# A change to a kernel

A Trainium2 kernel in raw Bass. Each change is traced through the code before it is run; then its result is given, and at the end why.

## The inputs

From the reference program:

~~~python
kernel_name = 'mk_gnn_preln_d1_gnn_r8_954763'
_drawn_inputs = setup_inputs
def setup_inputs(seed: int=0):
    np.random.seed(seed)
    _w = jnp.asarray
    def _rec_inputs():
        import jax
        import jax.numpy as jnp
        _gk = jax.random.key(seed)
        x = -0.000202 + 1 * jax.random.normal(jax.random.fold_in(_gk, 1), (12500, 128), jnp.float32)
        src = jax.random.randint(jax.random.fold_in(_gk, 2), (400000,), 0, 12500, jnp.int32)
        dst = jax.random.randint(jax.random.fold_in(_gk, 3), (400000,), 0, 12500, jnp.int32)
        _o = jnp.argsort(dst, stable=True)
        src = src[_o]
        dst = dst[_o]
        return (x, src, dst)
    x, src, dst = _rec_inputs()
    def _L0_gnn_setup():
        import jax, jax.numpy as jnp
        import numpy as np
        N_NODES = 6250
        N_EDGES = 100000
        DIM = 128
        BN_EPS = 1e-05
        key = jax.random.key(seed)
        ks = jax.random.split(key, 12)
        d = DIM
        s = 1.0 / np.sqrt(d)
        x = jax.random.normal(ks[0], (N_NODES, d), dtype=jnp.float32)
        edge_index = jax.random.randint(ks[1], (2, N_EDGES), 0, N_NODES, dtype=jnp.int64)
        W_msg = jax.random.uniform(ks[2], (d, d), jnp.float32, -s, s)
        b_msg = jax.random.uniform(ks[3], (d,), jnp.float32, -s, s)
        sa = 1.0 / np.sqrt(2 * d)
        W_att = jax.random.uniform(ks[4], (2 * d, 1), jnp.float32, -sa, sa)
        b_att = jax.random.uniform(ks[5], (1,), jnp.float32, -sa, sa)
        W_ih = jax.random.uniform(ks[6], (3 * d, d), jnp.float32, -s, s)
        b_ih = jax.random.uniform(ks[7], (3 * d,), jnp.float32, -s, s)
        W_hh = jax.random.uniform(ks[8], (3 * d, d), jnp.float32, -s, s)
        b_hh = jax.random.uniform(ks[9], (3 * d,), jnp.float32, -s, s)
        gamma = jnp.ones((d,), jnp.float32)
        beta = jnp.zeros((d,), jnp.float32)
        return {'x': x, 'edge_index': edge_index, 'W_msg': W_msg, 'b_msg': b_msg, 'W_att': W_att, 'b_att': b_att, 'W_ih': W_ih, 'b_ih': b_ih, 'W_hh': W_hh, 'b_hh': b_hh, 'gamma': gamma, 'beta': beta}
    _L0_gnn_all = _L0_gnn_setup()
    _L0_gnn_in = {k: v for k, v in _L0_gnn_all.items() if k in ('W_msg', 'b_msg', 'W_att', 'b_att', 'W_ih', 'b_ih', 'W_hh', 'b_hh', 'gamma', 'beta')}
    del _L0_gnn_all
    return {'x': x, 'src': src, 'dst': dst, 'L0_gnn_W_msg': _L0_gnn_in['W_msg'], 'L0_gnn_b_msg': _L0_gnn_in['b_msg'], 'L0_gnn_W_att': _L0_gnn_in['W_att'], 'L0_gnn_b_att': _L0_gnn_in['b_att'], 'L0_gnn_W_ih': _L0_gnn_in['W_ih'], 'L0_gnn_b_ih': _L0_gnn_in['b_ih'], 'L0_gnn_W_hh': _L0_gnn_in['W_hh'], 'L0_gnn_b_hh': _L0_gnn_in['b_hh'], 'L0_gnn_gamma': _L0_gnn_in['gamma'], 'L0_gnn_beta': _L0_gnn_in['beta']}
def setup_inputs(seed=0):
    import zlib
    import numpy as np
    out = dict(_drawn_inputs(seed))
    spreads = {'L0_gnn_gamma': (1.0, 0.2), 'L0_gnn_beta': (0.0, 0.1)}
    factors = {'L0_gnn_b_ih': 4.688, 'L0_gnn_b_hh': 4.889}
    for name, (base, spread) in spreads.items():
        noise = np.random.default_rng([zlib.crc32(name.encode()), seed]).standard_normal(out[name].shape)
        drawn = base * np.exp(spread * noise) if base else spread * noise
        out[name] = jnp.asarray(drawn.astype(out[name].dtype))
    for name, factor in factors.items():
        out[name] = (out[name] * factor).astype(out[name].dtype)
    return out
~~~

## The kernel

This version passes the check below. Parts that the changes do not touch are left out, as marked.

~~~python
from contextlib import ExitStack
import concourse.bass as bass
from concourse import mybir
F32 = mybir.dt.float32
I32 = mybir.dt.int32
U32 = mybir.dt.uint32
ALU = mybir.AluOpType
ACT = mybir.ActivationFunctionType
AX_X = mybir.AxisListType.X
ENGINE = mybir.EngineType
P = 128
SLOTS = 16
RING = 4
LAG = 2
CHUNK = 512
TPC = CHUNK // P
PER_TURN = 4
EPS = 1e-5
BOUNDED = "node ids and counts of blocks: 0 to the number of nodes by their definition"
def up(n, m):
    return -(-n // m) * m
def tiles_of(width):
    return [(j, min(P, width - j * P)) for j in range(-(-width // P))]
def earlier(turn, j, k):
    return (j - k, turn + 1) if j >= k else (j - k + SLOTS, turn)
def buffer_free(turn, j):
    if j + 1 >= RING:
        return turn * SLOTS + (j + 1 - RING)
    return 0 if isinstance(turn, int) else turn * SLOTS - (RING - 1 - j)
def uses(turn, b, ring):
    return turn * (PER_TURN // ring) + b // ring
def back(turn, b, k):
    return (turn, b - k) if b >= k else (turn - 1, b - k + PER_TURN)
def wait_reuse(engine, semaphore, times):
    if not (isinstance(times, int) and times == 0):
        engine.wait_ge(semaphore, times)
def gnn_program(nc, x, src, dst, W_msg, b_msg, W_att, b_att, W_ih, b_ih, W_hh, b_hh, gamma, beta, out):
    NODES, D = x.shape
    EDGES = src.shape[0]
    assert D == P and EDGES % P == 0
    TILES = EDGES // P
    ROWS = next(r for r in range(P, 0, -1) if TILES % r == 0)
    COLS = TILES // ROWS
    STEPS = up(TILES, SLOTS)
    TURNS = STEPS // SLOTS
    EXTRA = up((NODES - 1) // P, SLOTS)
    EXTRA_TURNS = EXTRA // SLOTS
    assert EXTRA <= P and 0 < TILES % SLOTS
    RAW = TURNS // 2
    WHOLE = TILES // SLOTS
    ROW = D + 1
    PAD = NODES + P
    CHUNKS = -(-NODES // CHUNK)
    LAST = NODES - (CHUNKS - 1) * CHUNK
    FULL_TURNS = (CHUNKS - 1) // PER_TURN
    assert PER_TURN * PER_TURN == SLOTS and TURNS % 2 == 0 and PER_TURN * (CHUNKS - 1) < RAW <= PER_TURN * CHUNKS
    assert (CHUNKS - 1) % PER_TURN == 0 and FULL_TURNS > 2
    assert COLS == CHUNKS
    BLOCKS = -(-NODES // P)
    LAST_BLOCK = NODES - (BLOCKS - 1) * P
    table = nc.dram_tensor("node_table", (NODES, ROW), F32, kind="Internal").ap()
    hT_dram = nc.dram_tensor("hT_spill", (P, NODES), F32, kind="Internal").ap()
    early_x_dram = nc.dram_tensor("early_x", (RAW * P, D), F32, kind="Internal").ap()
    early_rows_dram = nc.dram_tensor("early_rows", (RAW * P, ROW), F32, kind="Internal").ap()
    ex_starts_dram = nc.dram_tensor("extra_starts", (EXTRA, 1), I32, kind="Internal").ap()
    def early_of(c):
        return RAW - c * PER_TURN if isinstance(c, int) and c == CHUNKS - 1 else PER_TURN
    def width_of(c):
        return LAST if isinstance(c, int) and c == CHUNKS - 1 else CHUNK
    with ExitStack() as ctx:
        def sb(name, shape, dt=F32):
            return ctx.enter_context(nc.sbuf_tensor(name, shape, dt))
        def sem(name):
            return ctx.enter_context(nc.semaphore(name))
        def sems(name, n):
            return [sem(f"{name}{i}") for i in range(n)]
        ident = sb("ident", [P, P])
        ones = sb("ones", [P, P])
        before = sb("before", [P, P])
# ... lines 80 to 129 left out
        gate_ring = sb("gate_ring", [P, RING, P])
# ... lines 131 to 148 left out
        ps = ctx.enter_context(nc.psum_tensor("ps", [P, 8, 512], F32))
        def ps_rows(b, j):
            return ps[:, 2 + 2 * b + j // 2, (j % 2) * 256:(j % 2) * 256 + ROW]
        def ps_slot(j):
            return ps[:, j % RING, 0:P]
        R_SUM, Z_SUM, I_N, H_N = (slice(g * P, (g + 1) * P) for g in range(4))
# ... lines 155 to 188 left out
        idx_ready = sems("idx_ready", SLOTS // RING)
        gathered = sems("gathered", SLOTS)
        summed = sems("summed", SLOTS)
        gates_ready = sem("gates_ready")
        masks_ready = sem("masks_ready")
        steps_added = sem("steps_added")
# ... lines 195 to 224 left out
        ex_idx_first = sem("ex_idx_first")
        h_loaded = sem("h_loaded")
        block_free = sem("block_free")
        gru_summed = sem("gru_summed")
        r_done = sem("r_done")
        z_gate_done = sem("z_gate_done")
        gru_line = sem("gru_line")
        u_done = sem("u_done")
        n_done = sem("n_done")
        agg_complete = sem("agg_complete")
        x_back = sem("x_back")
        bn_line = sem("bn_line")
        bn_std = sem("bn_std")
        y_done = sems("y_done", 2)
        y_turned = sems("y_turned", 2)
        o_done = sems("o_done", 4)
        o_stored = sems("o_stored", 4)
        HALF = SLOTS // 2
        def window_starts(turn, j, engine):
            _, values = nc.values_load_multi_w_load_instructions(
                starts_all[0:1, bass.ds(turn * SLOTS + j, HALF)], engines=[engine],
                min_val=0, max_val=NODES, skip_runtime_bounds_check_because=BOUNDED)
            return list(values)
        def complete_blocks(turn, engine):
            _, (complete,) = nc.values_load_multi_w_load_instructions(
                complete_all[0:1, bass.ds(turn, 1)], engines=[engine], min_val=0, max_val=NODES,
                skip_runtime_bounds_check_because=BOUNDED)
            return complete
        def any_extra(eng, engine):
            _, (total,) = nc.values_load_multi_w_load_instructions(
                more_all[0:1, 0:1], engines=[engine], min_val=0, max_val=EXTRA,
                skip_runtime_bounds_check_because=BOUNDED)
            register = eng.alloc_register(f"extra_steps_{engine.name}")
            eng.reg_mov(register, total)
            return eng.If_ne(register, 0)
        block = ctx.enter_context(nc.Block())
        @block.sync
        def _(sp):
            def load_x(turn, b):
                c = PER_TURN * turn + b
                wait_reuse(sp, z_done[b], turn)
                if width_of(c) == CHUNK:
                    sp.dma_start(xbuf[:, b, :, :], x[bass.ds(c * CHUNK, CHUNK), :].rearrange("(t p) d -> p t d", p=P)
                                 ).then_inc(x_loaded[b], 16)
                else:
                    for j, n in tiles_of(LAST):
                        sp.dma_start(xbuf[0:n, b, j, :], x[c * CHUNK + j * P:c * CHUNK + j * P + n, :]
                                     ).then_inc(x_loaded[b], 16)
            def load_edges(turn, b):
                c = PER_TURN * turn + b
                done = uses(turn, b, 2) - 1
                for made in (src_made, dst_made):
                    wait_reuse(sp, made[b % 2], max(done, 0) if isinstance(turn, int) else done)
                for i, edges in enumerate((src, dst)):
                    sp.dma_start(edge_int[:, b, i, :], edges.rearrange("(p c e) -> p c e", c=COLS, e=P)[
                        :, bass.ds(c, 1), :].rearrange("p o e -> p (o e)")).then_inc(edges_loaded[b], 16)
            def store_h(turn, b):
                c = PER_TURN * turn + b
                sp.wait_ge(h_done[b % 2], uses(turn, b, 2) + 1)
                sp.dma_start(hT_dram[:, bass.ds(c * CHUNK, width_of(c))], hbuf[:, b % 2, 0:width_of(c)]
                             ).then_inc(h_stored[b % 2], 16)
            def store_early(turn, b):
                c = PER_TURN * turn + b
                n = early_of(c)
                sp.wait_ge(early_gathered[b], 16 * (PER_TURN * turn + n))
                sp.dma_start(early_x_dram[bass.ds(c * PER_TURN * P, n * P), :].rearrange("(t p) d -> p t d", p=P),
                             row_ring[:, b * PER_TURN:b * PER_TURN + n, 0:D]).then_inc(early_stored[b], 16)
            def store_rows(turn, b):
                c = PER_TURN * turn + b
                sp.wait_ge(rows_done[b % 2], uses(turn, b, 2) + 1)
                if width_of(c) == CHUNK:
                    sp.dma_start(table[bass.ds(c * CHUNK, CHUNK), :].rearrange("(t p) d -> p t d", p=P),
                                 rows_out[:, b % 2, :, :]).then_inc(table_stored[b % 2], 16)
                else:
                    for j, n in tiles_of(LAST):
                        sp.dma_start(table[c * CHUNK + j * P:c * CHUNK + j * P + n, :],
                                     rows_out[0:n, b % 2, j, :]).then_inc(table_stored[b % 2], 16)
# ... lines 302 to 315 left out
            sp.dma_start(ex_int[0:WHOLE - RAW, 0, :], src[0:WHOLE * SLOTS * P].rearrange("(t s e) -> t s e", s=SLOTS, e=P)[
                RAW:WHOLE, SLOTS - 1, :]).then_inc(early_src_loaded, 16)
            for b in range(3):
                if b:
# ... lines 320 to 360 left out
            def load_x_again(c, n):
                sp.dma_start(x_again[0:n, bass.ds(c, 1), :].rearrange("p o d -> p (o d)"),
                             x[bass.ds(c * P, n), :]).then_inc(x_back, 16)
# ... lines 364 to 373 left out
            def store_out(turn, b):
                c = PER_TURN * turn + b
                sp.wait_ge(o_done[b], turn + 1)
                if width_of(c) == CHUNK:
                    sp.dma_start(out[bass.ds(c * CHUNK, CHUNK), :].rearrange("(t p) d -> p t d", p=P),
                                 xbuf[:, b, :, :]).then_inc(o_stored[b], 16)
                else:
                    for j, n in tiles_of(LAST):
                        sp.dma_start(out[c * CHUNK + j * P:c * CHUNK + j * P + n, :], xbuf[0:n, b, j, :]
                                     ).then_inc(o_stored[b], 16)
# ... lines 384 to 391 left out
        def _(pool):
# ... lines 393 to 397 left out
            nc.gpsimd.iota(lane_p[:, :], [[0, 1]], base=0, channel_multiplier=1,
                           allow_small_or_imprecise_dtypes=True).then_inc(consts_made, 1)
            pool.wait_ge(consts_made, 5)
            nc.gpsimd.affine_select(out=ident[:, :], in_=ones[:, :], compare_op=ALU.is_equal, fill=0.0, base=0,
                                    pattern=[[1, P]], channel_multiplier=-1).then_inc(consts_made, 1)
            nc.gpsimd.affine_select(out=before[:, :], in_=ones[:, :], compare_op=ALU.is_gt, fill=0.0, base=0,
                                    pattern=[[1, P]], channel_multiplier=-1).then_inc(consts_made, 1)
            nc.gpsimd.memset(src_cols[:, TILES:], 0.0).then_inc(consts_made, 1)
            nc.gpsimd.memset(dst_cols[:, TILES:], -1.0).then_inc(consts_made, 1)
            nc.gpsimd.memset(starts_all[:, TILES:], NODES).then_inc(consts_made, 1)
            nc.gpsimd.memset(ex_f[0:RAW, 0, :], 0.0).then_inc(consts_made, 1)
            def gather_early(turn, b):
                c = PER_TURN * turn + b
                pool.wait_ge(early_idx_ready, c + 1)
                wait_reuse(pool, early_stored[b], 16 * turn)
                pool.sem_inc(waits_passed, 1)
                for i in range(b * PER_TURN, b * PER_TURN + early_of(c)):
                    nc.gpsimd.indirect_dma_start(
                        row_ring[:, i, 0:D], None, x,
                        bass.IndirectOffsetOnAxis(ap=idx_ring[:, i:i + 1], axis=0)).then_inc(early_gathered[b], 16)
            for b in range(PER_TURN):
                gather_early(0, b)
            with pool.Fori(1, FULL_TURNS) as turn:
                for b in range(PER_TURN):
                    gather_early(turn, b)
            gather_early(FULL_TURNS, 0)
            last_stores = 16 * (CHUNKS // 2 + len(tiles_of(LAST)))
            def gather(j):
                nc.gpsimd.indirect_dma_start(
                    row_ring[:, j, :], None, table,
                    bass.IndirectOffsetOnAxis(ap=idx_ring[:, j:j + 1], axis=0)).then_inc(gathered[j], 16)
            def steps(turn, slots):
                for j in range(slots):
                    pool.wait_ge(table_stored[0], last_stores)
                    pool.wait_ge(idx_ready[j // RING], turn)
                    pool.wait_ge(summed[j], turn)
                    gather(j)
            pool.wait_ge(table_stored[0], last_stores)
            pool.wait_ge(table_stored[1], 16 * (CHUNKS // 2))
            for b in range(PER_TURN):
                pool.wait_ge(early_stored[b], 16 * (FULL_TURNS + (b == 0)))
            for j in range(SLOTS):
                pool.wait_ge(idx_first, 1)
                gather(j)
            with pool.Fori(1, RAW) as turn:
                steps(turn, SLOTS)
            with pool.Fori(RAW, TURNS) as turn:
                steps(turn, SLOTS - 1)
            pool.wait_ge(more_totalled, 2)
            with any_extra(pool, ENGINE.Pool):
                pool.wait_ge(ex_idx_made, 1)
                for i, edges in enumerate((src, dst)):
                    nc.gpsimd.indirect_dma_start(
                        ex_int[0:EXTRA, i, :], None, edges.rearrange("(t e) -> t e", e=P),
                        bass.IndirectOffsetOnAxis(ap=ex_idx[0:EXTRA, :], axis=0)).then_inc(ex_gathered, 16)
                pool.wait_ge(ex_idx_first, 1)
                with pool.Fori(TURNS, TURNS + EXTRA_TURNS) as turn:
                    steps(turn, SLOTS)
        @block.scalar
        def _(act):
            def iteration(turn, b):
                c = PER_TURN * turn + b
                known = isinstance(turn, int)
                r = b % 2
                if not known or c < CHUNKS:
                    n = early_of(c)
                    wait_reuse(act, early_gathered[b], 16 * PER_TURN * turn)
                    nc.scalar.copy(idx_ring[:, b * PER_TURN:b * PER_TURN + n],
                                   early_cols[:, bass.ds(c * PER_TURN, n)]).then_inc(early_idx_ready, 1)
                if not known or 0 <= c - 2 < CHUNKS:
                    w = width_of(c - 2)
                    act.wait_ge(z_turned[r], uses(turn, b, 2))
                    if not known or c >= 4:
                        act.wait_ge(h_stored[r], 16 * (uses(turn, b, 2) - 1))
                        act.wait_ge(rows_summed[r], uses(turn, b, 2) - 1)
                    nc.scalar.activation(hbuf[:, r, 0:w], ps[:, r, 0:w], ACT.Relu).then_inc(h_done[r], 1)
                if not known or 0 <= c - 3 < CHUNKS:
                    d, w = c - 3, width_of(c - 3)
                    act.wait_ge(score_summed, d + 1)
                    nc.scalar.activation(dst_score[:, bass.ds(d * CHUNK, w)], ps[:, 6, 0:w], ACT.Identity,
                                         bias=b_att_all[:, 0:1]).then_inc(score_done, 1)
                if not known or 0 <= c - 2 < CHUNKS:
                    d = c - 2
                    act.wait_ge(edges_turned, d + 1)
                    for i, cols in enumerate((src_cols, dst_cols)):
                        last = nc.scalar.copy(cols[:, 0:TILES].rearrange("e (p c) -> e c p", c=COLS)[:, bass.ds(d, 1), :],
                                              ps[:, 7, i * P:i * P + ROWS].unsqueeze(1))
                    last.then_inc(edges_kept, 1)
                if not known or c < CHUNKS:
                    act.wait_ge(edges_loaded[b], 32 * (turn + 1))
                    wait_reuse(act, edges_turned, max(c - 1, 0) if known else c - 1)
                    nc.scalar.copy(edge_f[:, r, 0, :], edge_int[:, b, 0, :]).then_inc(src_made[r], 1)
                    n = len(tiles_of(width_of(c)))
# ... lines 491 to 515 left out
            for b in range(PER_TURN):
                act.wait_ge(early_gathered[b], 16 * (PER_TURN * FULL_TURNS + (early_of(CHUNKS - 1) if b == 0 else 0)))
            nc.scalar.copy(idx_ring[:, :], src_cols[:, 0:SLOTS]).then_inc(idx_first, 1)
            act.wait_ge(complete_made, 1)
            act.wait_ge(score_done, CHUNKS + 1)
            def gate(turn, j, start, landed, times):
                act.wait_ge(landed, 16 * times)
                if j % RING == RING - 1:
                    first = j + 1 - RING
                    nc.scalar.copy(idx_ring[:, first:j + 1], src_cols[:, bass.ds((turn + 1) * SLOTS + first, RING)]
                                   ).then_inc(idx_ready[j // RING], 1)
                wait_reuse(act, masks_ready, buffer_free(turn, j))
                nc.scalar.activation(gate_ring[:, j % RING, :], dst_score[:, bass.ds(start, P)], ACT.Sigmoid,
                                     bias=row_ring[:, j, D:ROW]).then_inc(gates_ready, 1)
            def gru_rz(c, w):
                act.wait_ge(gru_summed, c + 1)
                nc.scalar.activation(r_blk[:, 0:w], ps[:, 7, R_SUM][:, 0:w], ACT.Sigmoid, bias=b_rz[:, 0:1]
                                     ).then_inc(r_done, 1)
                nc.scalar.activation(z_blk[:, 0:w], ps[:, 7, Z_SUM][:, 0:w], ACT.Sigmoid, bias=b_rz[:, 1:2]
                                     ).then_inc(z_gate_done, 1)
            def gru_n(c, w):
                act.wait_ge(u_done, c + 1)
                nc.scalar.activation(n_blk[:, 0:w], t_blk[:, 0:w], ACT.Tanh, bias=b_gates[:, 2:3]).then_inc(n_done, 1)
# ... lines 539 to 541 left out
            def early_load(turn):
                wait_reuse(act, early_z_done, turn)
                act.dma_start(early_x[:, :], early_x_dram[bass.ds(turn * P, P), :]).then_inc(early_loaded, 16)
            def early_store(turn):
                act.wait_ge(early_rows_done, turn + 1)
                act.dma_start(early_rows_dram[bass.ds(turn * P, P), :], early_out[:, :]
                              ).then_inc(early_rows_stored, 16)
            def first_half(turn):
                starts = []
                complete = None if isinstance(turn, int) else complete_blocks(turn, ENGINE.Activation)
                for j in range(SLOTS):
                    if j % HALF == 0:
                        starts += window_starts(turn, j, ENGINE.Activation)
                    gate(turn, j, starts[j], gathered[j], turn + 1)
                    if j == 1 and not isinstance(turn, int):
                        early_store(turn - 1)
                    if j == 0:
                        early_load(turn)
                    if j == 8:
                        act.wait_ge(early_mv_done, turn + 1)
                        nc.scalar.activation(early_std[:, :], early_mv[:, 1:2], ACT.Sqrt, bias=eps[:, 0:1]
                                             ).then_inc(early_std_done, 1)
                    if j == 12:
                        act.wait_ge(early_turned, turn + 1)
                        nc.scalar.activation(early_h[:, :], ps[:, 4, 0:P], ACT.Relu).then_inc(early_h_done, 1)
                    if complete is not None:
                        gru_at(j, complete)
            def second_half(turn):
                starts = []
                complete = complete_blocks(turn, ENGINE.Activation)
                for j in range(SLOTS):
                    if j % HALF == 0:
                        starts += window_starts(turn, j, ENGINE.Activation)
                    if j < SLOTS - 1:
                        gate(turn, j, starts[j], gathered[j], turn + 1)
                    else:
                        gate(turn, j, starts[j], early_rows_loaded, turn - (RAW - 1))
                    if j == 3:
                        act.wait_ge(summed[SLOTS - 1], turn)
                        act.dma_start(row_ring[:, SLOTS - 1, :], early_rows_dram[bass.ds((turn - RAW) * P, P), :]
                                      ).then_inc(early_rows_loaded, 16)
                    gru_at(j, complete)
            def gru_at(j, complete):
                if j == SLOTS // 2 - 2:
                    with act.If_lt(blocks_through, complete):
                        gru_rz(act.snap(blocks_through, min_val=0, max_val=BLOCKS - 2), P)
                if j == SLOTS // 2 + 2:
                    with act.If_lt(blocks_through, complete):
                        gru_n(act.snap(blocks_through, min_val=0, max_val=BLOCKS - 2), P)
                        act.reg_add(blocks_through, blocks_through, 1)
            first_half(0)
            with act.Fori(1, RAW) as turn:
                first_half(turn)
            early_store(RAW - 1)
            act.wait_ge(early_rows_stored, 16 * RAW)
            with act.Fori(RAW, TURNS) as turn:
                second_half(turn)
            with any_extra(act, ENGINE.Activation):
                act.wait_ge(ex_kept, 1)
                nc.scalar.copy(idx_ring[:, :], src_cols[:, STEPS:STEPS + SLOTS]).then_inc(ex_idx_first, 1)
                act.wait_ge(ex_starts_loaded, 16)
                with act.Fori(TURNS, TURNS + EXTRA_TURNS) as turn:
                    starts = []
                for j in range(SLOTS):
                    if j % HALF == 0:
                        starts += window_starts(turn, j, ENGINE.Activation)
                        gate(turn, j, starts[j], gathered[j], turn + 1 if j < SLOTS - 1 else turn - (TURNS - RAW - 1))
            with act.Fori(act.snap(blocks_through, min_val=0, max_val=BLOCKS - 2), BLOCKS - 1) as c:
                gru_rz(c, P)
                gru_n(c, P)
            gru_rz(BLOCKS - 1, LAST_BLOCK)
            gru_n(BLOCKS - 1, LAST_BLOCK)
            act.wait_ge(bn_line, 1)
            nc.scalar.activation(bn[:, 0:1], bn_mv[:, 1:2], ACT.Sqrt, bias=eps[:, 0:1]).then_inc(bn_std, 1)
            act.wait_ge(bn_line, 5)
            def scale_step(turn, b):
                c, r = PER_TURN * turn + b, b % 2
                w = width_of(c)
                wait_reuse(act, y_turned[r], uses(turn, b, 2))
                nc.scalar.activation(hbuf[:, r, 0:w], agg[:, bass.ds(c * CHUNK, w)], ACT.Identity,
                                     bias=bn[:, 3:4], scale=bn[:, 2:3]).then_inc(y_done[r], 1)
            for b in range(PER_TURN):
                scale_step(0, b)
            with act.Fori(1, FULL_TURNS) as turn:
                for b in range(PER_TURN):
                    scale_step(turn, b)
            scale_step(FULL_TURNS, 0)
        @block.vector
        def _(dve):
            line = [0]
            def link(ins):
                line[0] += 1
                ins.then_inc(dve_line, 1)
                dve.wait_ge(dve_line, line[0])
            def iteration(turn, b):
                c = PER_TURN * turn + b
                known = isinstance(turn, int)
                if not known or c < CHUNKS:
                    tiles, r = tiles_of(width_of(c)), b % 2
                    dve.wait_ge(x_loaded[b], 16 * (turn + (1 if width_of(c) == CHUNK else len(tiles))))
                    for j, n in tiles:
                        last = nc.vector.bn_stats(stats[0:n, r, j, :], xbuf[0:n, b, j, :])
                    last.then_inc(stats_done[r], 1)
                    dve.wait_ge(stats_done[r], uses(turn, b, 2) + 1)
                    dve.sem_inc(waits_passed, 1)
                    for j, n in tiles:
                        last = nc.vector.bn_aggr(mv[0:n, r, j, :], stats[0:n, r, j, :])
                    last.then_inc(mv_done[r], 1)
                if not known or 0 <= c - 1 < CHUNKS:
# ... lines 651 to 656 left out
                    wait_reuse(dve, z_turned[r1], uses(t1, b1, 2))
                    dve.sem_inc(waits_passed, 1)
                    for j, n in tiles:
                        last = nc.vector.tensor_scalar(zbuf[0:n, r1, j, :], xbuf[0:n, b1, j, :],
# ... lines 661 to 663 left out
                if not known or c < CHUNKS:
                    dve.wait_ge(edges_loaded[b], 32 * (turn + 1))
                    wait_reuse(dve, edges_turned, max(c - 1, 0) if known else c - 1)
                    dve.sem_inc(waits_passed, 1)
                    nc.vector.tensor_scalar(edge_f[:, r, 1, :], edge_int[:, b, 1, :], edge_int[:, b, 1, 0:1], None,
                                            ALU.subtract).then_inc(dst_made[r], 1)
# ... lines 670 to 687 left out
            dve.wait_ge(early_src_loaded, 16)
            nc.vector.tensor_copy(ex_f[0:WHOLE - RAW, 0, :], ex_int[0:WHOLE - RAW, 0, :]).then_inc(early_src_made, 1)
            dve.wait_ge(early_src_turned, 1)
            nc.vector.tensor_copy(early_cols[:, :], ps[:, 5, 0:RAW]).then_inc(early_cols_made, 1)
            iteration(0, 0)
            iteration(0, 1)
# ... lines 694 to 725 left out
            def mask(turn, j):
                dve.wait_ge(gates_ready, turn * SLOTS + (j + 1))
                k, times = earlier(turn, j, RING)
                wait_reuse(dve, summed[k], times)
                nc.vector.scalar_tensor_tensor(
                    out=mask_ring[:, j % RING, :], in0=lane[:, :], scalar=dst_cols[:, bass.ds(turn * SLOTS + j, 1)],
                    in1=gate_ring[:, j % RING, :], op0=ALU.is_equal, op1=ALU.mult).then_inc(masks_ready, 1)
            def add(turn, j, start):
                dve.wait_ge(summed[j], turn + 1)
                wait_reuse(dve, steps_added, turn * SLOTS + j)
                window = agg[:, bass.ds(start, P)]
                nc.vector.tensor_tensor(window, ps_slot(j), window, ALU.add).then_inc(steps_added, 1)
            def gru_tu(c, w):
                dve.wait_ge(r_done, c + 1)
                dve.wait_ge(z_gate_done, c + 1)
                nc.vector.scalar_tensor_tensor(out=t_blk[:, 0:w], in0=ps[:, 7, H_N][:, 0:w], scalar=b_gates[:, 5:6],
                                               in1=r_blk[:, 0:w], op0=ALU.add, op1=ALU.mult).then_inc(gru_line, 1)
                dve.wait_ge(gru_line, 4 * c + 1)
                nc.vector.tensor_tensor(t_blk[:, 0:w], ps[:, 7, I_N][:, 0:w], t_blk[:, 0:w], ALU.add
                                        ).then_inc(u_done, 1)
            def gru_new(c, w):
                dve.wait_ge(n_done, c + 1)
                dve.wait_ge(h_loaded, 16 * (c + 1))
                new = agg[:, bass.ds(c * P, w)]
                nc.vector.tensor_tensor(t_blk[:, 0:w], h_blk[:, 0:w], n_blk[:, 0:w], ALU.subtract).then_inc(gru_line, 1)
                dve.wait_ge(gru_line, 4 * c + 2)
                nc.vector.tensor_tensor(t_blk[:, 0:w], z_blk[:, 0:w], t_blk[:, 0:w], ALU.mult).then_inc(gru_line, 1)
                dve.wait_ge(gru_line, 4 * c + 3)
                nc.vector.tensor_tensor(new, n_blk[:, 0:w], t_blk[:, 0:w], ALU.add).then_inc(gru_line, 1)
                dve.wait_ge(gru_line, 4 * c + 4)
                nc.vector.bn_stats(bn_all[:, bass.ds(c, 1), :].rearrange("p o s -> p (o s)"), new
                                   ).then_inc(block_free, 1)
# ... lines 758 to 762 left out
            def first_half(turn):
                starts = []
                complete = None if isinstance(turn, int) else complete_blocks(turn, ENGINE.DVE)
                for j in range(SLOTS):
                    if j % HALF == 0:
                        starts += window_starts(turn, j, ENGINE.DVE)
                    mask(turn, j)
                    if j >= LAG:
                        add(turn, j - LAG, starts[j - LAG])
                    if j == 4:
                        dve.wait_ge(early_loaded, 16 * (turn + 1))
                        nc.vector.bn_stats(early_stats[:, :], early_x[:, :]).then_inc(early_stats_done, 1)
                        dve.wait_ge(early_stats_done, turn + 1)
                        dve.sem_inc(waits_passed, 1)
                        nc.vector.bn_aggr(early_mv[:, :], early_stats[:, :]).then_inc(early_mv_done, 1)
                    if j == 9:
                        dve.wait_ge(early_std_done, turn + 1)
                        nc.vector.reciprocal(early_rstd[:, :], early_std[:, :]).then_inc(early_rstd_done, 1)
                        dve.wait_ge(early_rstd_done, turn + 1)
                        wait_reuse(dve, early_turned, turn)
                        dve.sem_inc(waits_passed, 1)
                        nc.vector.tensor_scalar(early_z[:, :], early_x[:, :], early_mv[:, 0:1], early_rstd[:, 0:1],
                                                ALU.subtract, ALU.mult).then_inc(early_z_done, 1)
                    if j == 15:
                        dve.wait_ge(early_summed, turn + 1)
                        wait_reuse(dve, early_rows_stored, 16 * turn)
                        nc.vector.tensor_tensor(early_out[:, :], ps[:, 5, 0:ROW], b_table[:, :], ALU.add
                                                ).then_inc(early_rows_done, 1)
                    if complete is not None:
                        gru_at(j, complete)
                for j in range(SLOTS - LAG, SLOTS):
                    add(turn, j, starts[j])
            def second_half(turn):
                starts = []
                complete = complete_blocks(turn, ENGINE.DVE)
                for j in range(SLOTS):
                    if j % HALF == 0:
                        starts += window_starts(turn, j, ENGINE.DVE)
                    mask(turn, j)
                    if j >= LAG:
                        add(turn, j - LAG, starts[j - LAG])
                    gru_at(j, complete)
                for j in range(SLOTS - LAG, SLOTS):
                    add(turn, j, starts[j])
            def gru_at(j, complete):
                if j == SLOTS // 2:
                    with dve.If_lt(blocks_through, complete):
                        gru_tu(dve.snap(blocks_through, min_val=0, max_val=BLOCKS - 2), P)
                if j == SLOTS // 2 + 4:
                    with dve.If_lt(blocks_through, complete):
                        gru_new(dve.snap(blocks_through, min_val=0, max_val=BLOCKS - 2), P)
                        dve.reg_add(blocks_through, blocks_through, 1)
            first_half(0)
            with dve.Fori(1, RAW) as turn:
                first_half(turn)
            with dve.Fori(RAW, TURNS) as turn:
                second_half(turn)
            with any_extra(dve, ENGINE.DVE):
                nc.vector.tensor_tensor_scan(more_sum[:, :], ones[0:ROWS, 0:COLS], more_f[:, :], 0.0, ALU.mult, ALU.add
                                             ).then_inc(prefix_made, 1)
                dve.wait_ge(prefix_summed, 1)
                link(nc.vector.tensor_copy(row_before[:, :], ps[0:ROWS, 7, 0:1]))
                link(nc.vector.tensor_scalar(more_sum[:, :], more_sum[:, :], row_before[:, 0:1], None, ALU.add))
                link(nc.vector.memset(count[:, :, :], 0.0))
                for c in range(COLS):
                    link(nc.vector.tensor_scalar(at_or_below[:, :], lane[0:ROWS, 0:EXTRA], more_sum[:, c:c + 1], None,
                                                 ALU.is_ge))
                    nc.vector.tensor_tensor(count[:, 0, :], count[:, 0, :], at_or_below[:, :], ALU.add)
                    link(nc.vector.scalar_tensor_tensor(
                        out=count[:, 1, :], in0=at_or_below[:, :], scalar=more_f[:, c:c + 1], in1=count[:, 1, :],
                        op0=ALU.mult, op1=ALU.add))
                nc.vector.tensor_copy(row_before[:, :], count[:, 0, 0:1]).then_inc(ex_counted, 1)
                dve.wait_ge(ex_counts_summed, 1)
                tile_k, done_k = ps[0:EXTRA, 7, 8:9], ps[0:EXTRA, 7, 16:17]
                e = ex[0:EXTRA, :]
                nc.vector.tensor_scalar(ex_idx[0:EXTRA, :], tile_k, float(TILES - 1), None, ALU.min
                                        ).then_inc(ex_idx_made, 1)
                nc.vector.tensor_scalar(e[:, 0:1], tile_k, float(TILES), None, ALU.is_ge)
                link(nc.vector.tensor_tensor(e[:, 1:2], lane_p[0:EXTRA, :], done_k, ALU.subtract))
                link(nc.vector.tensor_scalar(e[:, 1:2], e[:, 1:2], 1.0, float(P), ALU.add, ALU.mult))
# ... lines 843 to 848 left out
                link(nc.vector.tensor_copy(ex_start[0:EXTRA, :], e[:, 5:6]))
                nc.vector.tensor_scalar(ex_f[0:EXTRA, 1, :], ex_f[0:EXTRA, 1, :], e[:, 5:6], None, ALU.subtract
                                        ).then_inc(ex_made, 1)
                dve.wait_ge(ex_turned, 1)
                nc.vector.tensor_copy(src_cols[:, STEPS:STEPS + EXTRA], ps[:, 6, 0:EXTRA])
                nc.vector.tensor_copy(dst_cols[:, STEPS:STEPS + EXTRA], ps[:, 6, P:P + EXTRA]).then_inc(ex_kept, 1)
                dve.wait_ge(ex_starts_loaded, 16)
                dve.wait_ge(ex_kept, 1)
                with dve.Fori(TURNS, TURNS + EXTRA_TURNS) as turn:
                    starts = []
                for j in range(SLOTS):
# ... lines 860 to 879 left out
            def out_step(turn, b):
                c, r = PER_TURN * turn + b, b % 2
                dve.wait_ge(y_turned[r], uses(turn, b, 2) + 1)
                wait_reuse(dve, o_stored[b], 16 * turn)
                if width_of(c) == CHUNK:
                    last = nc.vector.tensor_tensor(xbuf[:, b, :, :], ps[:, r, :].rearrange("p (t d) -> p t d", d=D),
                                                   x_again[:, bass.ds(c * TPC, TPC), :], ALU.add)
                else:
                    for j, n in tiles_of(LAST):
                        last = nc.vector.tensor_tensor(xbuf[0:n, b, j, :], ps[0:n, r, j * P:(j + 1) * P],
                                                       x_again[0:n, c * TPC + j, :], ALU.add)
                last.then_inc(o_done[b], 1)
# ... lines 892 to 899 left out
        def _(pe):
# ... lines 901 to 933 left out
            pe.wait_ge(early_src_made, 1)
            nc.tensor.transpose(ps[:, 5, 0:RAW], ex_f[0:RAW, 0, :], ident[0:RAW, 0:RAW]).then_inc(early_src_turned, 1)
            iteration(0, 0)
            iteration(0, 1)
# ... lines 938 to 960 left out
            pe.wait_ge(complete_made, 1)
            def scatter(turn, j):
                pe.wait_ge(masks_ready, turn * SLOTS + (j + 1))
                wait_reuse(pe, steps_added, buffer_free(turn, j))
                nc.tensor.matmul(ps_slot(j), row_ring[:, j, 0:D], mask_ring[:, j % RING, :],
                                 start=True, stop=True).then_inc(summed[j], 1)
            def gru(c, w):
                pe.wait_ge(h_loaded, 16 * (c + 1))
                pe.wait_ge(block_free, c + 1)
                a, h = agg[:, bass.ds(c * P, w)], h_blk[:, 0:w]
                for g, part in enumerate((R_SUM, Z_SUM)):
                    nc.tensor.matmul(ps[:, 7, part][:, 0:w], gates[:, 3 + g, :], h, start=True, stop=False)
                    nc.tensor.matmul(ps[:, 7, part][:, 0:w], gates[:, g, :], a, start=False, stop=True)
                nc.tensor.matmul(ps[:, 7, H_N][:, 0:w], gates[:, 5, :], h, start=True, stop=True)
                nc.tensor.matmul(ps[:, 7, I_N][:, 0:w], gates[:, 2, :], a, start=True, stop=True
                                 ).then_inc(gru_summed, 1)
            blocks_through = pe.alloc_register("pe_blocks_through")
            pe.reg_mov(blocks_through, 0)
            def gru_in_turn(turn, complete):
                with pe.If_lt(blocks_through, complete):
                    pe.wait_ge(steps_added, turn * SLOTS)
                    gru(pe.snap(blocks_through, min_val=0, max_val=BLOCKS - 2), P)
                    pe.reg_add(blocks_through, blocks_through, 1)
            def first_half(turn):
                complete = None if isinstance(turn, int) else complete_blocks(turn, ENGINE.PE)
                for j in range(SLOTS):
                    scatter(turn, j)
                    if j == 1 and complete is not None:
                        gru_in_turn(turn, complete)
                    if j == 10:
                        pe.wait_ge(early_z_done, turn + 1)
                        wait_reuse(pe, early_h_done, turn)
                        nc.tensor.transpose(ps[:, 4, 0:P], early_z[:, :], ident[:, :]).then_inc(early_turned, 1)
                    if j == 13:
                        pe.wait_ge(early_h_done, turn + 1)
                        wait_reuse(pe, early_rows_done, turn)
                        nc.tensor.matmul(ps[:, 5, 0:ROW], early_h[:, :], w_table[:, :], start=True, stop=True
                                         ).then_inc(early_summed, 1)
            first_half(0)
            with pe.Fori(1, RAW) as turn:
                first_half(turn)
            with pe.Fori(RAW, TURNS) as turn:
                complete = complete_blocks(turn, ENGINE.PE)
                for j in range(SLOTS):
                    scatter(turn, j)
                    if j == 1:
                        gru_in_turn(turn, complete)
            with any_extra(pe, ENGINE.PE):
                pe.wait_ge(prefix_made, 1)
                nc.tensor.matmul(ps[0:ROWS, 7, 0:1], before[0:ROWS, 0:ROWS], more_sum[:, COLS - 1:COLS],
                                 start=True, stop=True).then_inc(prefix_summed, 1)
                pe.wait_ge(ex_counted, 1)
                nc.tensor.matmul(ps[0:EXTRA, 7, 8:9], count[:, 0, :], ones[0:ROWS, 0:1], start=True, stop=True)
                nc.tensor.matmul(ps[0:EXTRA, 7, 16:17], count[:, 1, :], ones[0:ROWS, 0:1], start=True, stop=True
                                 ).then_inc(ex_counts_summed, 1)
                pe.wait_ge(ex_made, 1)
                for i in range(2):
                    last = nc.tensor.transpose(ps[:, 6, i * P:i * P + EXTRA], ex_f[0:EXTRA, i, :],
                                               ident[0:EXTRA, 0:EXTRA])
                last.then_inc(ex_turned, 1)
                with pe.Fori(TURNS, TURNS + EXTRA_TURNS) as turn:
                    for j in range(SLOTS):
                        scatter(turn, j)
            pe.wait_ge(agg_complete, 1)
            with pe.Fori(pe.snap(blocks_through, min_val=0, max_val=BLOCKS - 2), BLOCKS - 1) as c:
                gru(c, P)
            gru(BLOCKS - 1, LAST_BLOCK)
            def back_step(turn, b):
                c, r = PER_TURN * turn + b, b % 2
                pe.wait_ge(y_done[r], uses(turn, b, 2) + 1)
                if not isinstance(turn, int) or c >= 2:
                    t2, b2 = back(turn, b, 2)
                    pe.wait_ge(o_done[b2], t2 + 1)
                for j, n in tiles_of(width_of(c)):
                    last = nc.tensor.transpose(ps[0:n, r, j * P:(j + 1) * P], hbuf[:, r, j * P:j * P + n], ident[:, :])
                last.then_inc(y_turned[r], 1)
            for b in range(PER_TURN):
                back_step(0, b)
            with pe.Fori(1, FULL_TURNS) as turn:
                for b in range(PER_TURN):
                    back_step(turn, b)
            back_step(FULL_TURNS, 0)
_INS = ['x', 'src', 'dst', 'L0_gnn_W_msg', 'L0_gnn_b_msg', 'L0_gnn_W_att', 'L0_gnn_b_att', 'L0_gnn_W_ih',
        'L0_gnn_b_ih', 'L0_gnn_W_hh', 'L0_gnn_b_hh', 'L0_gnn_gamma', 'L0_gnn_beta']
def kernel(**inputs):
# ... lines 1046 to 1051 left out
    for name in _INS:
        a = _np.ascontiguousarray(inputs[name])
        arrays[f"in_{name}_dram"] = a
        args.append(nc.dram_tensor(f"in_{name}_dram", a.shape, _mybir.dt.from_np(a.dtype), kind="ExternalInput").ap())
    shape = inputs['x'].shape
    args.append(nc.dram_tensor("out_0_dram", shape, _mybir.dt.float32, kind="ExternalOutput").ap())
# ... lines 1058 to 1061 left out
~~~

## The check

Each version is built for the chip and then run in the instruction-level simulator with its race detector on. The run must end, and the outputs must be finite and agree with the reference within bounds. A version can fail by a data race, a semaphore race, a deadlock, NaN or inf, wrong values, a read of memory that it has not written, or a refusal by the build. The simulator fills memory that was never written with NaN and refuses most reads of bytes that still belong to an earlier tile.

## Change 1, to the kernel above

~~~diff
--- before.py
+++ after.py
@@ -26,7 +26,7 @@
 def buffer_free(turn, j):
     if j + 1 >= RING:
         return turn * SLOTS + (j + 1 - RING)
-    return 0 if isinstance(turn, int) else turn * SLOTS - (RING - 1 - j)
+    return 0 if isinstance(turn, int) and turn == 0 else turn * SLOTS - (RING - 1 - j)
 def uses(turn, b, ring):
     return turn * (PER_TURN // ring) + b // ring
 def back(turn, b, k):
@@ -43,6 +43,7 @@
     COLS = TILES // ROWS
     STEPS = up(TILES, SLOTS)
     TURNS = STEPS // SLOTS
+    PADDED = STEPS - TILES
     EXTRA = up((NODES - 1) // P, SLOTS)
     EXTRA_TURNS = EXTRA // SLOTS
     assert EXTRA <= P and 0 < TILES % SLOTS
@@ -240,6 +241,9 @@
         o_done = sems("o_done", 4)
         o_stored = sems("o_stored", 4)
         HALF = SLOTS // 2
+        def count_padded(engine, *counters):
+            for counter in counters:
+                engine.sem_inc(counter, PADDED)
         def window_starts(turn, j, engine):
             _, values = nc.values_load_multi_w_load_instructions(
                 starts_all[0:1, bass.ds(turn * SLOTS + j, HALF)], engines=[engine],
@@ -441,8 +445,9 @@
                 gather(j)
             with pool.Fori(1, RAW) as turn:
                 steps(turn, SLOTS)
-            with pool.Fori(RAW, TURNS) as turn:
+            with pool.Fori(RAW, TURNS - 1) as turn:
                 steps(turn, SLOTS - 1)
+            steps(TURNS - 1, SLOTS - PADDED)
             pool.wait_ge(more_totalled, 2)
             with any_extra(pool, ENGINE.Pool):
                 pool.wait_ge(ex_idx_made, 1)
@@ -566,21 +571,22 @@
                         nc.scalar.activation(early_h[:, :], ps[:, 4, 0:P], ACT.Relu).then_inc(early_h_done, 1)
                     if complete is not None:
                         gru_at(j, complete)
-            def second_half(turn):
+            def second_half(turn, slots):
                 starts = []
-                complete = complete_blocks(turn, ENGINE.Activation)
-                for j in range(SLOTS):
+                complete = None if isinstance(turn, int) else complete_blocks(turn, ENGINE.Activation)
+                for j in range(slots):
                     if j % HALF == 0:
                         starts += window_starts(turn, j, ENGINE.Activation)
                     if j < SLOTS - 1:
                         gate(turn, j, starts[j], gathered[j], turn + 1)
                     else:
                         gate(turn, j, starts[j], early_rows_loaded, turn - (RAW - 1))
-                    if j == 3:
+                    if j == 3 and slots == SLOTS:
                         act.wait_ge(summed[SLOTS - 1], turn)
                         act.dma_start(row_ring[:, SLOTS - 1, :], early_rows_dram[bass.ds((turn - RAW) * P, P), :]
                                       ).then_inc(early_rows_loaded, 16)
-                    gru_at(j, complete)
+                    if complete is not None:
+                        gru_at(j, complete)
             def gru_at(j, complete):
                 if j == SLOTS // 2 - 2:
                     with act.If_lt(blocks_through, complete):
@@ -594,9 +600,13 @@
                 first_half(turn)
             early_store(RAW - 1)
             act.wait_ge(early_rows_stored, 16 * RAW)
-            with act.Fori(RAW, TURNS) as turn:
-                second_half(turn)
+            with act.Fori(RAW, TURNS - 1) as turn:
+                second_half(turn, SLOTS)
+            second_half(TURNS - 1, SLOTS - PADDED)
             with any_extra(act, ENGINE.Activation):
+                count_padded(act, gates_ready)
+                for q in range((SLOTS - PADDED) // RING, SLOTS // RING):
+                    act.sem_inc(idx_ready[q], 1)
                 act.wait_ge(ex_kept, 1)
                 nc.scalar.copy(idx_ring[:, :], src_cols[:, STEPS:STEPS + SLOTS]).then_inc(ex_idx_first, 1)
                 act.wait_ge(ex_starts_loaded, 16)
@@ -605,7 +615,8 @@
                 for j in range(SLOTS):
                     if j % HALF == 0:
                         starts += window_starts(turn, j, ENGINE.Activation)
-                        gate(turn, j, starts[j], gathered[j], turn + 1 if j < SLOTS - 1 else turn - (TURNS - RAW - 1))
+                        times = turn + 1 if j < SLOTS - PADDED else turn if j < SLOTS - 1 else turn - (TURNS - RAW - 1)
+                        gate(turn, j, starts[j], gathered[j], times)
             with act.Fori(act.snap(blocks_through, min_val=0, max_val=BLOCKS - 2), BLOCKS - 1) as c:
                 gru_rz(c, P)
                 gru_n(c, P)
@@ -792,17 +803,18 @@
                         gru_at(j, complete)
                 for j in range(SLOTS - LAG, SLOTS):
                     add(turn, j, starts[j])
-            def second_half(turn):
+            def second_half(turn, slots):
                 starts = []
-                complete = complete_blocks(turn, ENGINE.DVE)
-                for j in range(SLOTS):
+                complete = None if isinstance(turn, int) else complete_blocks(turn, ENGINE.DVE)
+                for j in range(slots):
                     if j % HALF == 0:
                         starts += window_starts(turn, j, ENGINE.DVE)
                     mask(turn, j)
                     if j >= LAG:
                         add(turn, j - LAG, starts[j - LAG])
-                    gru_at(j, complete)
-                for j in range(SLOTS - LAG, SLOTS):
+                    if complete is not None:
+                        gru_at(j, complete)
+                for j in range(slots - LAG, slots):
                     add(turn, j, starts[j])
             def gru_at(j, complete):
                 if j == SLOTS // 2:
@@ -815,9 +827,11 @@
             first_half(0)
             with dve.Fori(1, RAW) as turn:
                 first_half(turn)
-            with dve.Fori(RAW, TURNS) as turn:
-                second_half(turn)
+            with dve.Fori(RAW, TURNS - 1) as turn:
+                second_half(turn, SLOTS)
+            second_half(TURNS - 1, SLOTS - PADDED)
             with any_extra(dve, ENGINE.DVE):
+                count_padded(dve, masks_ready, steps_added)
                 nc.vector.tensor_tensor_scan(more_sum[:, :], ones[0:ROWS, 0:COLS], more_f[:, :], 0.0, ALU.mult, ALU.add
                                              ).then_inc(prefix_made, 1)
                 dve.wait_ge(prefix_summed, 1)
@@ -999,13 +1013,17 @@
             first_half(0)
             with pe.Fori(1, RAW) as turn:
                 first_half(turn)
-            with pe.Fori(RAW, TURNS) as turn:
+            with pe.Fori(RAW, TURNS - 1) as turn:
                 complete = complete_blocks(turn, ENGINE.PE)
                 for j in range(SLOTS):
                     scatter(turn, j)
                     if j == 1:
                         gru_in_turn(turn, complete)
+            for j in range(SLOTS - PADDED):
+                scatter(TURNS - 1, j)
             with any_extra(pe, ENGINE.PE):
+                for j in range(SLOTS - PADDED, SLOTS):
+                    pe.sem_inc(summed[j], 1)
                 pe.wait_ge(prefix_made, 1)
                 nc.tensor.matmul(ps[0:ROWS, 7, 0:1], before[0:ROWS, 0:ROWS], more_sum[:, COLS - 1:COLS],
                                  start=True, stop=True).then_inc(prefix_summed, 1)
~~~

### Trace

1. Hunks in order.
- `buffer_free`: the zero result is limited to `turn == 0`. Used by `gate` and `scatter`.
- `PADDED = STEPS - TILES` and `count_padded`, a `sem_inc` of PADDED.
- Pool: loop ends at `TURNS - 1`, then a static `steps(TURNS - 1, SLOTS - PADDED)`. Touches idx_ready, summed, gathered, row_ring.
- ACT: `second_half(turn, slots)`; the last turn is static, without the slot 15 load and without `gru_at`. Inside `any_extra`, increments on gates_ready and idx_ready[q], and new `times`.
- DVE: the same split for masks and adds; inside `any_extra`, masks_ready and steps_added are raised.
- PE: the last turn becomes a static run of scatters without `gru_in_turn`; summed[j] is raised inside `any_extra`.

2. Constants. TILES = 400000/128 = 3125. ROWS = 125, COLS = 25, STEPS = 3136, TURNS = 196, RAW = 98, WHOLE = 195, PADDED = 11. The last turn, 195, has 5 slots: tiles 3120 to 3124, exactly the remaining real tiles. EXTRA = up(97, 16) = 112. BLOCKS = 98. All real tiles are still covered.

3. `buffer_free`. Turn 0, j = 0..2 gives 0, as before. Turn 195, j = 0 gives 3120 - 3 = 3117; j = 2 gives 3119; j = 3 gives 3120; j = 4 gives 3121. Would the old form have been unsafe? For static 195 it would have returned 0 and dropped the wait, so the new condition is needed and supplies it. At j = 0, step 3120 reuses ring entry 0, last used by step 3116, which is counted once the value is 3117. Correct for both `masks_ready` and `steps_added`.

4. Pool, turn 195. `pool.wait_ge(idx_ready[j // RING], turn)` needs 195. Each quarter is raised once per turn in `gate` at j = 3, 7, 11, 15, so turns 0..194 give 195. Slots 0..3 use quarter 0, slot 4 uses quarter 1, refilled in turn 194 at j = 7 from columns 3124..3127. `summed[j] >= 195` is met by the scatters of turns 0..194. Middle trip, turn 150: `steps(turn, SLOTS - 1)` is unchanged. Slots 0..4 end with 196 gathers each, slots 5..14 with 195.

5. ACT, turn 195. `gate` waits `16 * 196` on gathered[0..4], all issued. At j = 3 it copies src_cols 3136..3139 into idx_ring 0..3. Could this overwrite indices a gather is still reading? ACT has by then waited for gathered[0] to gathered[3] at 3136, the full increments of those gathers, so the reads are finished. Who wrote the source? `memset(src_cols[:, TILES:], 0.0)` covers columns from 3125, and baseline turn 195 read the same columns. Slot 4 makes no copy, and no later gather follows unless the extra branch runs.

6. Window starts. `window_starts(195, 0, engine)` loads entries 3120..3127. Entries 3125 and up come from `memset(starts_all[:, TILES:], NODES)`, and only starts[0..4] are used. Bounds 0..NODES hold. A static turn is already passed this way by `first_half(0)`.

7. DVE, turn 195. `mask(195, 0)` waits gates_ready 3121; `earlier(195, 0, 4)` is (12, 195), and summed[12] reached 195 in turn 194. `mask(195, 4)` gets (0, 196), raised by `scatter(195, 0)`. The loop issues adds 0, 1, 2; the tail `range(slots - LAG, slots)` is 3, 4. Each real step is added once. Add 0 waits steps_added 3120, add 4 waits 3124; the final value is 3125.

8. PE, turn 195. `scatter` waits masks_ready 3121..3125, all produced. Step 3124 goes to bank 0 and needs steps_added 3121, given by add 0, which does not depend on it. Can the cycle ACT, DVE, PE, DVE close on itself? ACT gate 4 needs masks_ready 3121, mask 4 needs summed[0] = 196, scatter 0 needs mask 0 and steps_added 3117. Every wait points to the same step or an earlier one, and on DVE add j stands behind mask j + LAG, with LAG = 2 below RING = 4, so no cycle forms.

9. Slot 15. Loads `early_rows_loaded` now run in turns 98..194, 97 of them. `gate` in turn 194 at j = 15 waits 16 * (194 - 97) = 16 * 97. Turn 98 waits 16. The dropped load was early tile 97, whose edges are padding: ex_f receives only WHOLE - RAW = 97 real rows. Nothing real is lost. The dropped wait on summed[15] protected only that load.

10. GRU. ACT, DVE and PE all omit turn 195, so their `blocks_through` registers stay equal. The remaining blocks run in `Fori(blocks_through, BLOCKS - 1)`, after `pe.wait_ge(agg_complete, 1)`. Counters `u_done`, `n_done`, `gru_line` go by block number, so moving a block later keeps them exact. The snapshot still lies in 0..96.

11. Removed padding adds. Padded dst columns hold -1.0, so their masks matched no lane and contributed zero, into columns from NODES on. The printed GRU takes `agg[:, c*P : c*P + w]`, with LAST_BLOCK = 84 at the end, so never past NODES. No printed read depended on those writes.

12. Extra branch. Does it run for these inputs? Sorted dst with about 32 edges per node makes a tile of 128 edges span about five nodes, so windows of 128 nodes suffice and the total should be zero. Its counts would still agree: gates_ready, masks_ready and steps_added 3125 + 11 = 3136; idx_ready[1..3] 195 + 1; summed[5..15] 195 + 1. `times`: slots 0..4 have 196 gathers and need 197; slots 5..14 have 195 and need 196 = turn; slot 15 had 98 and needs 99 = 196 - 97. The indentation around the ACT gate predates this change.

13. Totals outside the branch. gates_ready, masks_ready and steps_added now stop at 3125 instead of 3136. Does any later wait ask for 3136? No printed wait after the turns, outside `any_extra`, does. Any wait before `agg_complete` is raised lies in left-out lines 860 to 879, so it cannot be checked; a wait there for STEPS would hang.

14. PSUM after the turns. The last adds read banks 3 and 0; `back_step` writes banks 0 and 1 only after y_done, far behind the batch-norm chain, which follows the GRU and hence agg_complete. GRU uses bank 7 alone. The Trainium skill makes a collision a matter of bank and quadrant, and these banks differ from the scatter banks.

15. Weighing. The riskiest new access is the reuse of ring entries in the static last turn, closed by `turn * SLOTS - (RING - 1 - j)` now applying to static turns. The printed lines give exact counts, full coverage of tiles and no broken order. The one reservation is a possible unseen wait on the total of steps_added, whose failure would be a hang. The forecast is a pass.

Verdict before the run: it passes the check (chance of passing: 73 in 100).

### Result

The version passed the check.

## Why change 1 passed

A near version failed with a data race:

~~~text
RaceCondition: Single-core race (core 0)
WRITE(gate_ring) without proper synchronization with prior op READ(gate_ring) which is DVE instruction #7707, but this WRITE is only synchronized with DVE instructions through #7705.
[cut]
~~~

From that version to this one:

~~~diff
--- before.py
+++ after.py
@@ -27,5 +27,5 @@
     if j + 1 >= RING:
         return turn * SLOTS + (j + 1 - RING)
-    return 0 if isinstance(turn, int) else turn * SLOTS - (RING - 1 - j)
+    return 0 if isinstance(turn, int) and turn == 0 else turn * SLOTS - (RING - 1 - j)
 def uses(turn, b, ring):
     return turn * (PER_TURN // ring) + b // ring
~~~

The riskiest place is the static last turn, `second_half(TURNS - 1, SLOTS - PADDED)`. In the kernel before the change, turn 195 ran inside `act.Fori(RAW, TURNS)`, so `turn` was no Python int and `buffer_free` gave the real count. As an int, 195 would get 0 for j = 0 to 2, and `wait_reuse` would emit no wait.

By the code, `gate(195, 0)` is step 3120 and writes ring entry 0, last read by mask 3116. It therefore needs `masks_ready` at 3117. Without that wait, the newest mask wait on ACT is the one of `gate(194, 15)`, at 194·16 + 12 = 3116, which covers masks only through 3115. The wait on `gathered[0]` leads back only to mask 3104.

The near version's message says the same: a WRITE of `gate_ring` against DVE READ #7707, synchronized only through #7705. In `second_half`, one `add` is issued between two masks, so #7705 is likely mask 3115 and #7707 mask 3116; the message names neither. With `and turn == 0`, the waits are 3117, 3118 and 3119 for j = 0, 1, 2, and the formula for j = 3 and 4 already gave 3120 and 3121. The deciding rule comes from the code and is confirmed by the message: a ring entry may be rewritten only once its last reader is known complete, here by that reader's count.

On a chip. No chip run of this version is shown, and a pass in the simulator leaves that open.

The trace in hindsight. Step 3 decided it: it asked whether the old form was unsafe for a static 195 and found that it "would have returned 0 and dropped the wait", with 3117 as the right count. The near version's race bears this out. Step 14 ends with a false clause: banks 0 and 1, which `back_step` writes, are also scatter banks of `ps_slot`; what keeps them apart is the order through `y_done` that the step names, and only bank 7 differs. Step 13 left open a wait on the total of 3136 in left-out lines; the pass shows that no such wait hung this run. Step 12 judged from edge density that `any_extra` is not entered and checked only counts on entering it, so its repaired counters stay unproven. Step 10 rests on `complete_all`, whose making is left out.

To carry over. When a turn is peeled out of a register loop and becomes a Python int, check every helper that tests `isinstance(turn, int)`: a shortcut meant for turn 0 can drop the wait that protects a ring entry.
